# A change to a kernel

A Trainium2 kernel in raw Bass. Each change is traced through the code before it is run; then its result is given, and at the end why.

## The inputs

From the reference program:

~~~python
kernel_name = 'mk_gnn_preln_d1_gnn_r8_7d2c9c'
~~~

The reference program's inputs, by name, type and shape:

~~~text
x: float32 [6250, 128]
src: int32 [100000]
dst: int32 [100000]
edge_type_8: int32 [100000]
node_type_8: int32 [6250]
L0_gnn_Wk: float32 [2, 8, 128, 128]
L0_gnn_Wq: float32 [2, 8, 128, 128]
L0_gnn_Wv: float32 [2, 8, 128, 128]
L0_gnn_Wa: float32 [2, 8, 128, 128]
L0_gnn_pri: float32 [2, 8, 8]
L0_gnn_Watt: float32 [2, 8, 8, 16, 16]
L0_gnn_Wmsg: float32 [2, 8, 8, 16, 16]
L0_gnn_skip: float32 [2, 8]
L0_gnn_ln_g: float32 [2, 128]
L0_gnn_ln_b: float32 [2, 128]
L0_gnn_Wff: float32 [128, 128]
L0_gnn_bff: float32 [128]
~~~

## The kernel

This version passes the check below. Parts that the changes do not touch are left out, as marked.

~~~python
import concourse.bass as bass
from concourse import mybir
from contextlib import ExitStack
F32 = mybir.dt.float32
BF16 = mybir.dt.bfloat16
I32 = mybir.dt.int32
ALU = mybir.AluOpType
ACT = mybir.ActivationFunctionType
AX = mybir.AxisListType
P = 128
N = 6250
E = 100000
D = 128
H = 8
HS = D // H
TN = 8
R = 8
L = 2
NT = 50
NP = NT * P
TT = N // P + TN
# ... lines 22 to 25 left out
U = 3
T = B * G
# ... lines 28 to 44 left out
def constants(nc, sb, sem, weights):
    c = {}
    c["bd"] = [[sb(f"bd{l}_{i}", [P, R, 2 * HS]) for i in range(2)] for l in range(L)]
    c["pri"] = [sb(f"pri{l}", [P, R]) for l in range(L)]
# ... lines 49 to 54 left out
    c["row"] = sb("row_iota", [P, P])
    c["before"] = sb("before", [P, P])
# ... lines 57 to 61 left out
    c["number_i"], c["number"] = sb("number_i", [P, 1], I32), sb("number", [P, 1])
    made, copied = sem("constants_made"), sem("constants_copied")
    with nc.sbuf_tensor("iota_i", [P, P], I32) as iota_i, nc.Block() as block:
# ... lines 65 to 86 left out
        def _(dve):
            dve.wait_ge(made, 9)
            nc.vector.tensor_copy(c["number"][:, :], c["number_i"][:, :]).then_inc(copied, 1)
            nc.vector.tensor_copy(c["row"][:, :], iota_i[:, :]).then_inc(copied, 1)
# ... lines 91 to 101 left out
def edge_lists(nc, c, sem, x, ntype, dst, src, etype, edge_dst, edge_key, unsorted, tab, scratch, weights):
# ... lines 103 to 106 left out
    with ExitStack() as st:
        sb = lambda n, sh, d=F32: st.enter_context(nc.sbuf_tensor(n, sh, d))
# ... lines 109 to 111 left out
        falls, count, one = sb("l_falls", [Q, W]), sb("l_count", [Q, 1]), sb("l_one", [Q, 1])
        type_row, type_f, kind_of = sb("l_type_row", [NT, P], I32), sb("l_type_f", [NT, P]), sb("l_kind_of", [P, NT])
        one_of = sb("l_one_of", [P, TN, NT])
        order = {n: sb(f"l_order_{n}", [P, TN, NT]) for n in ("all", "run", "at")}
        ends_, size, tiles_, upto, shift_ = (sb(f"l_{n}", [P, TN]) for n in ("ends", "size", "tiles", "upto", "shift"))
        size_i = sb("l_size_i", [P, TN], I32)
        place, astray, place_i, part_i = sb("l_place", [P, NT]), sb("l_astray", [P, NT]), sb("l_place_i", [P, NT], I32), sb("l_part_i", [P, NT], I32)
        place_lo = sb("l_place_lo", [P, NT])
        place_hi = sb("l_place_hi", [P, NT])
# ... lines 121 to 127 stand in the diff
            @block.sync
            def _(sp):
                whole = N // P
                sp.wait_ge(s["filled"], 1)
                sp.dma_start(type_row[0:whole, :], ntype[0:whole * P].rearrange("(t p) -> t p", p=P)).then_inc(s["kinds_in"], 16)
                sp.dma_start(type_row[whole:whole + 1, 0:N - whole * P], ntype[whole * P:N].rearrange("(o p) -> o p", o=1)).then_inc(s["kinds_in"], 16)
                for to, of in ((dsts, dst), (srcs, src), (rels, etype)):
                    sp.dma_start(to[0:EVEN, :], of[0:EVEN * W].rearrange("(p w) -> p w", w=W)).then_inc(s["loaded"], 16)
                sp.wait_ge(s["filled"], 5)
                for to, of in ((dsts, dst), (srcs, src), (rels, etype)):
                    sp.dma_start(to[EVEN:full, :], of[EVEN * W:full * W].rearrange("(p w) -> p w", w=W)).then_inc(s["loaded"], 16)
                    sp.dma_start(to[full:full + 1, 0:rest], of[full * W:E].rearrange("(p w) -> p w", p=1)).then_inc(s["loaded"], 16)
                sp.wait_ge(s["loaded"], 144)
                sp.dma_start(edge_dst[1:EP + 1].rearrange("(p w) -> p w", w=W), dsts[:, :]).then_inc(s["stored"], 16)
                sp.dma_start(edge_dst[0:1].rearrange("(p w) -> p w", p=1), lead[:, :]).then_inc(s["stored"], 16)
                sp.wait_ge(s["keyed"], 1)
# ... lines 144 to 150 stand in the diff
                v = nc.vector
                k = [0]
                def then(ins):
                    k[0] += 1
                    ins.then_inc(s["order"], 1)
                    dve.wait_ge(s["order"], k[0])
                def per_kind(a):
                    return a[:, :].rearrange("p (k o) -> p k o", o=1).to_broadcast([P, TN, NT])
                flat = lambda a: a[:, :, :].rearrange("p k t -> p (k t)")
                v.memset(type_row[:, :], TN).then_inc(s["filled"], 1)
                v.memset(dsts[EVEN:Q, :], N).then_inc(s["filled"], 1)
# ... lines 162 to 165 left out
                v.memset(blank_q[:, :, :], 0.0).then_inc(s["filled"], 1)
# ... lines 167 to 169 left out
                then(v.tensor_copy(tab["row_b"][:, :], c["row"][:, :]))
# ... lines 171 to 173 left out
                v.scalar_tensor_tensor(out=srcs[:, :], in0=srcs[:, :], scalar=float(R), in1=rels[:, :],
                                       op0=ALU.mult, op1=ALU.add).then_inc(s["keyed"], 1)
                dve.wait_ge(s["pe"], 1)
                then(v.tensor_copy(kind_of[:, :], ps_kind[:, 0:NT]))
                then(v.tensor_tensor(one_of[:, :, :], kind_of[:, :].rearrange("p (o t) -> p o t", o=1).to_broadcast([P, TN, NT]),
# ... lines 179 to 182 left out
                then(v.tensor_tensor_scan(flat(order["run"]), flat(order["all"]), flat(order["all"]), 0.0, ALU.add, ALU.max))
                then(v.tensor_copy(ends_[:, :], order["run"][:, :, NT - 1]))
# ... lines 185 to 192 left out
                then(v.scalar_tensor_tensor(out=shift_[:, :], in0=shift_[:, :], scalar=float(P), in1=ends_[:, :], op0=ALU.mult, op1=ALU.subtract))
                then(v.tensor_tensor(shift_[:, :], shift_[:, :], size[:, :], ALU.add))
                then(v.tensor_tensor(order["at"][:, :, :], order["run"][:, :, :], order["all"][:, :, :], ALU.subtract))
                then(v.tensor_tensor(order["at"][:, :, :], order["at"][:, :, :], per_kind(shift_), ALU.add))
                then(v.tensor_tensor(flat(order["at"]), flat(order["at"]), ps_before[:, 0:TN * NT], ALU.add))
                then(v.tensor_tensor(order["at"][:, :, :], order["at"][:, :, :], one_of[:, :, :], ALU.mult))
                then(v.reduce_sum(place[:, :], order["at"][:, :, :].rearrange("p k t -> p t k"), axis=AX.X))
                then(v.tensor_scalar(astray[:, :], kind_of[:, :], float(TN), AWAY, ALU.is_equal, ALU.mult))
# ... lines 201 to 206 left out
                then(v.tensor_tensor(tab["at_place"][:, :, :], tab["row_b"][:, :].rearrange("p (o e) -> p o e", o=1).to_broadcast([P, NT, P]),
                                     place_lo[:, :].rearrange("p (t o) -> p t o", o=1).to_broadcast([P, NT, P]), ALU.is_equal))
                then(v.tensor_tensor(tab["in_tile"][:, :, :], tab["row_b"][:, 0:TT].rearrange("p (o e) -> p o e", o=1).to_broadcast([P, NT, TT]),
                                     place_hi[:, :].rearrange("p (t o) -> p t o", o=1).to_broadcast([P, NT, TT]), ALU.is_equal))
                then(v.tensor_scalar(hi_of[:, :], c["row"][:, 0:NT], float(NOWHERE), None, ALU.subtract))
                then(v.tensor_scalar(lo_of[:, :], hi_of[:, :], 0.0, c["number"][:, 0:1], ALU.mult, ALU.add))
                for n, a in enumerate((hi_of, lo_of)):
                    then(v.tensor_tensor(numbers[:, :, n, :], tab["in_tile"][:, :, :],
                                         a[:, :].rearrange("p (t o) -> p t o", o=1).to_broadcast([P, NT, TT]), ALU.mult))
# ... lines 216 to 218 left out
                v.reduce_sum(count[:, :], falls[:, :], axis=AX.X).then_inc(s["counted"], 1)
                then(v.tensor_copy(tile_n[:, :], c["row"][:, 0:TT]))
                then(v.tensor_tensor(reached[:, :, :], tile_n[:, :].rearrange("p (t o) -> p t o", o=1).to_broadcast([P, TT, TN]),
                                     upto[:, :].rearrange("p (o k) -> p o k", o=1).to_broadcast([P, TT, TN]), ALU.is_ge))
                then(v.reduce_sum(kind[:, :], reached[:, :, :], axis=AX.X))
                then(v.tensor_scalar(kind[:, :], kind[:, :], TN - 1.0, None, ALU.min))
                then(v.tensor_copy(tab["tile_type"][:, :], kind[0:1, :]))
                then(v.tensor_tensor(tab["type"][:, :, :], kind[:, :].rearrange("p (t o) -> p t o", o=1).to_broadcast([P, TT, TN]),
                                     c["type_iota"][:, :].rearrange("p (o k) -> p o k", o=1).to_broadcast([P, TT, TN]), ALU.is_equal))
# ... lines 228 to 234 stand in the diff
            def _(pe):
                t = nc.tensor
                pe.wait_ge(s["ready"], 1)
                t.transpose(ps_kind[:, 0:NT], type_f[:, :], c["ident"][0:NT, 0:NT]).then_inc(s["pe"], 1)
                pe.wait_ge(s["ready"], 2)
                kinds = one_of[:, :, :].rearrange("p k t -> p (k t)")
                t.matmul(ps_before[:, 0:TN * NT], c["before"][:, :], kinds, start=True, stop=True)
                t.matmul(ps_all[:, 0:TN * NT], c["ones"][:, :], kinds, start=True, stop=True).then_inc(s["pe"], 1)
                pe.wait_ge(s["ready"], 3)
# ... lines 244 to 251 left out
            def _(act):
                act.wait_ge(s["filled"], 7 + 2 * L)
                with nc.allow_non_contiguous_dma(reason="small weights, once"):
                    for l in range(L):
# ... lines 256 to 260 left out
                        for hd in range(H):
                            nc.scalar.dma_start(c["pri"][l][hd * HS:(hd + 1) * HS, :],
                                                weights["pri"][l, hd:hd + 1, :].to_broadcast([HS, R])).then_inc(c["relations_in"], 16)
                        nc.scalar.dma_start(c["skip"][l][:, :], weights["skip"][l:l + 1, :].to_broadcast([P, TN])).then_inc(c["relations_in"], 16)
# ... lines 265 to 270 left out
def edge_sort(nc, c, sem, edge_dst, edge_key, unsorted, slots):
    s = Signals(sem, "sort")
    C1, C2 = 10, 6
    with ExitStack() as st:
        sb = lambda n, sh, d=F32: st.enter_context(nc.sbuf_tensor(f"s_{n}", sh, d))
        dst, key = sb("dst", [P, T], I32), sb("key", [P, T], I32)
        dstf, number = sb("dstf", [P, T]), sb("number", [P, T])
        after, diag, same = sb("after", [P, P]), sb("diag", [P, P]), sb("same", [P, P])
        zero, count, run = sb("zero", [P, NT]), sb("count", [P, NT]), sb("run", [P, NT])
        col, rank, total, held, place = (sb(n, [P, 1]) for n in ("col", "rank", "total", "held", "place"))
        idx, key_c, to, to1 = (sb(n, [P, 1], I32) for n in ("idx", "key_c", "to", "to1"))
# ... lines 282 to 289 left out
        with nc.Block() as block:
            @block.sync
            def _(sp):
                with where_unsorted(sp):
                    sp.dma_start(dst[:, :], by_edge(edge_dst[1:EP + 1])).then_inc(s["loaded"], 16)
                    sp.dma_start(key[:, :], by_edge(edge_key)).then_inc(s["loaded"], 16)
                    sp.wait_ge(s["dv"], 1)
# ... lines 297 to 299 left out
                    sp.wait_ge(s["dv"], 4 + T * C1 + 3)
# ... lines 301 to 303 left out
            def _(dve):
                v = nc.vector
                def chain(at):
                    k = [0]
                    def then(ins, wait=True):
                        k[0] += 1
                        ins.then_inc(s["dv"], 1)
                        if wait:
                            dve.wait_ge(s["dv"], at + k[0])
                    return then
                with where_unsorted(dve):
# ... lines 315 to 320 left out
                    with dve.Fori(0, T) as t:
# ... lines 322 to 325 left out
                        then(v.tensor_scalar(diag[:, :], c["ident"][:, :], col[:, 0:1], None, ALU.mult))
# ... lines 327 to 329 left out
                        then(v.tensor_tensor(same[:, :], same[:, :], after[:, :], ALU.mult))
# ... lines 331 to 333 left out
                        then(v.tensor_copy(number[:, bass.ds(t, 1)], rank[:, :]))
# ... lines 335 to 341 left out
                    with dve.Fori(0, T) as t:
# ... lines 343 to 346 left out
                        then(v.tensor_copy(rank[:, :], number[:, bass.ds(t, 1)]))
# ... lines 348 to 351 left out
                    v.memset(zero[:, :], 0.0).then_inc(s["dv"], 1)
            @block.tensor
            def _(pe):
                with where_unsorted(pe):
                    with pe.Fori(0, T) as t:
                        pe.wait_ge(s["dv"], t * C1 + 7)
                        nc.tensor.matmul(ps[:, :], c["ones"][:, :], diag[:, :], start=True, stop=True).then_inc(s["pe"], 1)
                    pe.wait_ge(s["dv"], 4 + T * C1 + 1)
                    nc.tensor.matmul(ps1[:, :], c["before"][:, :], run[:, NT - 1:NT], start=True, stop=True).then_inc(s["pe"], 1)
            @block.gpsimd
            def _(pool):
# ... lines 363 to 366 left out
                with where_unsorted(pool):
                    pool.wait_ge(s["slots"], 16)
                    ready()
                    with pool.Fori(0, T) as t:
                        pool.wait_ge(s["dv"], t * C1 + 6)
                        ready()
                        g.indirect_dma_start(out=held[:, :], out_offset=None, in_=slots[:, :], in_offset=at(idx)).then_inc(s["got"], 16)
                        pool.wait_ge(s["dv"], t * C1 + (4 + C1))
                        ready()
                        g.indirect_dma_start(out=slots[:, :], out_offset=at(idx), in_=total[:, :], in_offset=None).then_inc(s["put"], 16)
# ... lines 377 to 380 left out
                    with pool.Fori(0, T) as t:
                        pool.wait_ge(s["dv"], t * C2 + (4 + T * C1 + 4))
                        ready()
                        g.indirect_dma_start(out=held[:, :], out_offset=None, in_=slots[:, :], in_offset=at(idx)).then_inc(s["got"], 16)
                        pool.wait_ge(s["dv"], t * C2 + (4 + T * C1 + 3 + C2))
                        ready()
                        g.indirect_dma_start(out=edge_dst.rearrange("(e o) -> e o", o=1), out_offset=at(to1), in_=idx[:, :],
                                             in_offset=None).then_inc(s["put"], 16)
                        g.indirect_dma_start(out=edge_key.rearrange("(e o) -> e o", o=1), out_offset=at(to), in_=key_c[:, :],
                                             in_offset=None).then_inc(s["put"], 16)
# ... lines 391 to 394 left out
def edge_tables(nc, c, sem, x, edge_dst, edge_key, tab, scratch):
    s = Signals(sem, "tables")
    with ExitStack() as st:
        sb = lambda n, sh, d=F32: st.enter_context(nc.sbuf_tensor(n, sh, d))
        cur, prev, key, lo_i, hi_i = (sb(f"e_{n}", [Q, W], I32) for n in ("cur", "prev", "key", "lo_i", "hi_i"))
# ... lines 400 to 406 left out
        HOTS = 4
        ROUNDS = B // HOTS
        AHEAD = 10
        hot_lo = [sb(f"e_hot_lo{u}", [P, P, G], BF16) for u in range(HOTS)]
        hot_hi = [sb(f"e_hot_hi{u}", [P, NT, G], BF16) for u in range(HOTS)]
        zero_b = sb("e_zero_b", [P, P], BF16)
        zero_rank = sb("e_zero_rank", [P, G], BF16)
        has, pre, tot, run, num, cf = (sb(f"e_{n}", [P, NT]) for n in ("has", "pre", "tot", "run", "num", "cf"))
        n_i = sb("e_n_i", [P, NT], I32)
        slot, slot_i = sb("e_slot", [P, NT]), sb("e_slot_i", [P, NT], I32)
# ... lines 417 to 422 stand in the diff
        ps_slot = st.enter_context(nc.psum_tensor("e_ps_slot", [P, 512], F32))
        LOADS = 2
        TL = TT // LOADS
        x_in = [s[f"x_in{n}"] for n in range(LOADS)]
        tiles_of = lambda a: a.rearrange("p (q k) -> p k q", k=K7)
        with nc.Block() as block:
            @block.sync
            def _(sp):
                sp.dma_start(cur[:, :], edge_dst[1:EP + 1].rearrange("(p w) -> p w", w=W)).then_inc(s["loaded"], 16)
                sp.dma_start(prev[:, :], edge_dst[0:EP].rearrange("(p w) -> p w", w=W)).then_inc(s["loaded"], 16)
                sp.dma_start(key[:, :], edge_key.rearrange("(p w) -> p w", w=W)).then_inc(s["loaded"], 16)
                sp.wait_ge(s["dv"], 12)
                w0_d = scratch["w0"].rearrange("(b s) -> b s", s=NB)
                with nc.allow_non_contiguous_dma(reason="a few words, once"):
                    sp.dma_start(w0_d[:, 0:K7], w0_i[0:Q:2, :]).then_inc(s["stored"], 16)
                    sp.dma_start(w0_d[:, K7:G], w0_i[1:Q:2, :]).then_inc(s["stored"], 16)
                    sp.dma_start(w0_d[:, G:NB], w0_i[0:Q:2, 0:NB - G]).then_inc(s["stored"], 16)
                sp.dma_start(scratch["new"].rearrange("(p w) -> p w", w=K7), new_f[:, :]).then_inc(s["stored"], 16)
                sp.dma_start(scratch["pas"].rearrange("(p w) -> p w", w=K7), pas_f[:, :]).then_inc(s["stored"], 16)
                sp.wait_ge(s["rank16"], 1)
                sp.wait_ge(s["pads"], 2)
                sp.dma_start(scratch["rank16"][0:EP].rearrange("(p w) -> p w", w=W), rank_b[:, :]).then_inc(s["stored"], 16)
                sp.dma_start(scratch["rank16"][EP:EP + G * P].rearrange("(p w) -> p w", w=G), zero_rank[:, :]).then_inc(s["stored"], 16)
                sp.wait_ge(s["stored"], 112)
                sp.dma_start(tab["w0"][:, :], scratch["w0"].rearrange("(p w) -> p w", p=1)).then_inc(s["rows_in"], 16)
                for to, of in ((tab["new"], scratch["new"]), (tab["pass"], scratch["pas"])):
                    sp.dma_start(to[:, :], of.rearrange("(p w) -> p w", p=1).to_broadcast([H, T])).then_inc(s["rows_in"], 16)
                rank_d = scratch["rank16"][0:EP].rearrange("(b g o e) -> g o b e", g=G, e=P, o=1)
                for g in range(G):
                    sp.dma_start(tab["ranks"][g * H:(g + 1) * H, :, :], rank_d[g].to_broadcast([H, B, P])).then_inc(s["lrb_in"], 16)
                sp.wait_ge(s["rows_in"], 48)
                for n in range(LOADS):
                    part = slice(n * TL, (n + 1) * TL)
                    sp.wait_ge(x_in[n], 16 * TL)
                    sp.dma_start(scratch["rows"][n * TL * P:(n + 1) * TL * P, :].rearrange("(t p) d -> p t d", p=P), tab["x"][:, part, :]).then_inc(s["stored"], 16)
                sp.wait_ge(s["stored"], 112 + 16 * LOADS)
                sp.wait_ge(s["lrb_in"], 16 * G)
            @block.vector
            def _(dve):
                v = nc.vector
                n = [0]
                def did(ins):
                    ins.then_inc(s["dv"], 1)
                    n[0] += 1
                def then(ins):
                    did(ins)
                    dve.wait_ge(s["dv"], n[0])
                dve.wait_ge(s["loaded"], 48)
                did(v.tensor_tensor(start[:, :], cur[:, :], prev[:, :], ALU.not_equal))
                did(v.tensor_copy(keyf[:, :], key[:, :]))
                did(v.tensor_scalar(lo_i[:, :], cur[:, :], P - 1, None, ALU.bitwise_and))
                then(v.tensor_scalar(hi_i[:, :], cur[:, :], 7, None, ALU.arith_shift_right))
                did(v.tensor_copy(lo[:, :], lo_i[:, :]))
                did(v.tensor_copy(hi[:, :], hi_i[:, :]))
                then(v.tensor_tensor_scan(cid[:, :], start[:, :], start[:, :], 0.0, ALU.add, ALU.max))
                dve.wait_ge(s["pe"], 1)
                then(v.tensor_scalar(cid[:, :], cid[:, :], ps_s[0:Q, 0:1], -1.0, ALU.add, ALU.add))
                c3 = cid[:, :].rearrange("p (k e) -> p k e", e=P)
                r3 = rank[:, :].rearrange("p (k e) -> p k e", e=P)
                s3 = start[:, :].rearrange("p (k e) -> p k e", e=P)
                did(v.tensor_copy(w0_i[:, :], c3[:, :, 0]))
                then(v.tensor_tensor(r3, c3, c3[:, :, 0:1].to_broadcast([Q, K7, P]), ALU.subtract))
                then(v.tensor_scalar(new_f[:, :], s3[:, :, 0], -BIG, None, ALU.mult))
                v.tensor_copy(rank_b[:, :], rank[:, :]).then_inc(s["rank16"], 1)
                did(v.scalar_tensor_tensor(out=pas_f[:, :], in0=r3[:, :, P - 1], scalar=-BIG, in1=new_f[:, :],
                                           op0=ALU.mult, op1=ALU.add))
                then(v.tensor_copy(row_of[:, :, :], c["row"][:, :].rearrange("p (r o) -> p r o", o=1).to_broadcast([P, P, G])))
                dve.wait_ge(s["pe"], 2)
                did(v.tensor_copy(tiles_of(tab["key"][:, 0:T]), ps_t[0][:, 0:K7, 0:Q]))
                dve.wait_ge(s["pe"], 4)
                then(v.tensor_copy(tiles_of(hi_t[:, :]), ps_t[0][:, 0:K7, 0:Q]))
                dve.wait_ge(s["lows"], 1)
                def hots(b, u, i):
                    if i is not None:
                        dve.wait_ge(s["counted"], b - HOTS + 1)
                    v.tensor_tensor(hot_lo[u][:, :, :], row_of[:, :, :],
                                    lo_t[:, bass.ds(b * G, G)].rearrange("p (o g) -> p o g", o=1).to_broadcast([P, P, G]),
                                    ALU.is_equal).then_inc(s["hot"], 1)
                    v.tensor_tensor(hot_hi[u][:, :, :], row_of[:, 0:NT, :],
                                    hi_t[:, bass.ds(b * G, G)].rearrange("p (o g) -> p o g", o=1).to_broadcast([P, NT, G]),
# ... lines 503 to 511 left out
                did(v.tensor_copy(num[:, :], n_i[:, :]))
                dve.wait_ge(s["pe"], 5)
                did(v.tensor_copy(pre[:, :], ps_s[:, 64:64 + NT]))
# ... lines 515 to 521 left out
                then(v.tensor_tensor(pre[:, :], pre[:, :], has[:, :], ALU.mult))
                then(v.tensor_tensor(slot[:, :], cf[:, :], pre[:, :], ALU.add))
                then(v.tensor_copy(slot_i[:, :], slot[:, :]))
                did(v.tensor_scalar(part_i[:, :], slot_i[:, :], P - 1, None, ALU.bitwise_and))
                then(v.tensor_scalar(slot_i[:, :], slot_i[:, :], 7, None, ALU.arith_shift_right))
                did(v.tensor_copy(slot_lo[:, :], part_i[:, :]))
                then(v.tensor_scalar(slot_hi[:, :], slot_i[:, :], float(NOWHERE), None, ALU.subtract))
                for k, a in enumerate((slot_hi, slot_lo)):
                    v.tensor_tensor(slots[:, :, k, :], tab["in_tile"][:, :, :],
                                    a[:, :].rearrange("p (t o) -> p t o", o=1).to_broadcast([P, NT, TT]), ALU.mult).then_inc(s["slots"], 1)
# ... lines 532 to 543 stand in the diff
                nc.scalar.activation(tiles_of(lo_t[:, :]), ps_t[1][:, 0:K7, 0:Q], ACT.Copy).then_inc(s["lows"], 1)
            @block.tensor
            def _(pe):
                t = nc.tensor
                pe.wait_ge(s["dv"], 7)
                t.matmul(ps_s[0:Q, 0:1], c["before"][0:Q, 0:Q], cid[:, W - 1:W], start=True, stop=True).then_inc(s["pe"], 1)
                for i, a in enumerate((keyf, lo, hi)):
                    pe.wait_ge(s["dv"], (7, 7, 14)[i])
                    for k in range(K7):
                        last = t.transpose(ps_t[i % 2][:, k, 0:Q], a[:, k * P:(k + 1) * P], c["ident"][0:Q, 0:Q])
                    last.then_inc(s["pe"], 1)
                pe.wait_ge(s["filled"], 1)
                t.matmul(ps_h[:, :], zero_b[:, :], zero_b[:, 0:NT], start=True, stop=False)
                def count(b, u):
                    pe.wait_ge(s["hot"], b * 2 + 2)
                    for g in range(G):
                        last = t.matmul(ps_h[:, :], hot_lo[u][:, :, g], hot_hi[u][:, :, g], start=False, stop=False)
                    last.then_inc(s["counted"], 1)
                with pe.Fori(0, ROUNDS) as i:
                    for u in range(HOTS):
                        count(i * HOTS + u, u)
                t.matmul(ps_h[:, :], zero_b[:, :], zero_b[:, 0:NT], start=False, stop=True).then_inc(s["counted"], 1)
                pe.wait_ge(s["dv"], 16)
                t.matmul(ps_s[:, 64:64 + NT], c["before"][:, :], has[:, :], start=True, stop=True)
                t.matmul(ps_s[:, 128:128 + NT], c["ones"][:, :], has[:, :], start=True, stop=True).then_inc(s["pe"], 1)
                pe.wait_ge(s["slots"], 2)
                for i in range(NT):
                    last = t.matmul(ps_slot[:, 0:2 * TT], tab["at_place"][:, i, :], slots[:, i, :, :].rearrange("p a t -> p (a t)"),
                                    start=i == 0, stop=i == NT - 1)
                last.then_inc(s["pe"], 1)
            @block.gpsimd
            def _(pool):
                g = nc.gpsimd
                g.memset(zero_b[:, :], 0.0).then_inc(s["filled"], 1)
                g.iota(n_i[:, :], [[P, NT]], base=0, channel_multiplier=1).then_inc(s["filled"], 1)
                g.memset(zero_rank[:, :], 0.0).then_inc(s["pads"], 1)
                g.memset(tab["key"][:, T:T + U * G], 0).then_inc(s["pads"], 1)
                for i in range(TT):
                    if i >= AHEAD:
                        pool.wait_ge(s["counted"], i - AHEAD + 1)
                    g.indirect_dma_start(out=tab["x"][:, i, :], out_offset=None, in_=x[:, :], in_offset=bass.IndirectOffsetOnAxis(ap=tab["id"][:, i:i + 1], axis=0),
                                         bounds_check=N - 1, oob_is_err=False).then_inc(x_in[i // TL], 16)
# ... lines 586 to 588 left out
def node_stage(nc, c, s, own, spent, l, tab, scratch, acc, weights, out):
    first, last = l == 0, l == L
    KV, NQ, AG = 3, 3, 8
    ABOUT = 4
    GROUPS = -(-NT // ABOUT)
    HALF_R = R * 2 * HS
    kv_put, q_put, ag_in = own["kv_put"], own["q_put"], own["ag_in"]
    def count(signals, at, times):
        turns = len(signals)
        before = l if signals is not ag_in else l - 1
        return 16 * (before * len(range(at % turns, TT, turns)) + times)
    with ExitStack() as st:
        sb = lambda n, sh, d=F32: st.enter_context(nc.sbuf_tensor(f"n{l}_{n}", sh, d))
# ... lines 602 to 611 left out
        if not first:
            al, by_type, gates = sb("al", [P, TT]), sb("by_type", [P, TT, TN]), sb("gates", [P, TN])
            skip, gain, shift = c["skip"][l - 1], c["gain"][l - 1], c["shift"][l - 1]
            agg = sb("agg", [P, NT, D])
            ag = [sb(f"ag{u}", [P, D]) for u in range(AG)]
# ... lines 617 to 620 left out
        if not last:
# ... lines 622 to 625 left out
            q_sb = [sb(f"q_sb{u}", [P, D]) for u in range(NQ)]
            kv = [sb(f"kv{u}", [P, R, 2, D]) for u in range(KV)]
        else:
            wff, bff = sb("wff", [P, D]), sb("bff", [P, D])
            gain_in, shift_in = sb("gain_in", [P, D]), sb("shift_in", [P, D])
            y = [sb(f"y{u}", [P, D]) for u in range(NQ)]
# ... lines 632 to 638 left out
        with nc.Block(no_gpsimd_drain=True) as block:
            @block.sync
            def _(sp):
# ... lines 642 to 644 left out
                if not first:
                    a_d = scratch["agg"].rearrange("(p t) d -> p t d", t=NT)
                    for k in range(GROUPS):
                        n = min(ABOUT, NT - k * ABOUT)
                        sp.wait_ge(s["agg_a" if k % 2 else "agg_v"], k // 2 + 1)
                        load(a_d[:, k * ABOUT:k * ABOUT + n, :], agg[:, k * ABOUT:k * ABOUT + n, :], s["agg_out"])
                if last:
                    load(gain_in[:, :], weights["ln_g"][l - 2:l - 1, :].to_broadcast([P, D]), s["w_small"])
                    load(shift_in[:, :], weights["ln_b"][l - 2:l - 1, :].to_broadcast([P, D]), s["w_small"])
                    load(bff[:, :], weights["bff"].rearrange("(o d) -> o d", o=1).to_broadcast([P, D]), s["w_small"])
                    load(wff[:, :], weights["Wff"], s["w_small"])
                    load(xr[:, :, :], scratch["rows"].rearrange("(t p) d -> p t d", p=P), s["xr"])
            @block.vector
            def _(dve):
# ... lines 659 to 666 stand in the diff
                        v.tensor_copy(agg[:, k * ABOUT:k * ABOUT + n, :].rearrange("p g d -> p (g d)"), wide[:, k % 4, 0:n * D]).then_inc(s["agg_v"], 1)
                    dve.wait_ge(s["gates"], 1)
                    v.tensor_tensor(by_type[:, :, :], tab["type"][:, :, :],
                                    gates[:, :].rearrange("p (o t) -> p o t", o=1).to_broadcast([P, TT, TN]), ALU.mult).then_inc(s["by_type"], 1)
                    dve.wait_ge(s["by_type"], 1)
                    v.reduce_sum(al[:, :], by_type[:, :, :], axis=AX.X).then_inc(s["al"], 1)
                    dve.wait_ge(s["al"], 1)
                if last:
                    dve.wait_ge(s["w_small"], 16 * 4)
                if not last:
                    dve.wait_ge(c["relations_in"], 16 * 3 * (H + 1) * L)
                    v.tensor_scalar(pri[:, :], pri[:, :], float(HS) ** -0.5, None, ALU.mult).then_inc(s["pri"], 1)
                    dve.wait_ge(s["pri"], 1)
                    v.tensor_tensor(bd[0][:, :, :], bd[0][:, :, :],
                                    pri[:, :].rearrange("p (r o) -> p r o", o=1).to_broadcast([P, R, 2 * HS]),
                                    ALU.mult).then_inc(s["built"], 1)
# ... lines 683 to 701 left out
                def residual(i):
                    v.tensor_tensor(h[:, i, :], h[:, i, :], gain_in[:, :], ALU.mult).then_inc(s["h_gain"], 1)
# ... lines 704 to 711 left out
                def mix(i):
                    u = i % 2
                    dve.wait_ge(s["differ"], i + 1)
                    v.scalar_tensor_tensor(out=h[:, i, :], in0=act_out[u][:, :], scalar=al[:, i:i + 1], in1=h[:, i, :],
                                           op0=ALU.mult, op1=ALU.add).then_inc(s["mix"], 1)
# ... lines 717 to 730 left out
                def inverses(k):
# ... lines 732 to 734 left out
                    if first:
                        dve.wait_ge(s["rstd"], k + 1)
                        v.scalar_tensor_tensor(out=off[:, four], in0=mean_var[:, four, 0], scalar=-1.0, in1=rstd[:, four],
                                               op0=ALU.mult, op1=ALU.mult).then_inc(s["off"], 1)
                def normalise(i):
                    dve.wait_ge(s["rstd"], i // 4 + 1)
                    v.tensor_scalar(h[:, i, :], h[:, i, :], mean_var[:, i, 0:1], rstd[:, i:i + 1],
                                    ALU.subtract, ALU.mult).then_inc(s["norm"], 1)
                def flags(k):
# ... lines 744 to 748 left out
                    v.tensor_scalar(of[:, :, 1:P], of[:, :, 1:P], -BIG, None, ALU.mult).then_inc(s["flag_ends"], 1)
                def rows_out(i, q):
                    if q == 2:
                        dve.wait_ge(s["rel"], i + 1)
                        if i >= KV:
                            dve.wait_ge(kv_put[i % KV], count(kv_put, i, i // KV))
                    v.tensor_copy(kv[i % KV][:, :, :, q * 32:(q + 1) * 32].rearrange("p r a f -> p a r f"),
                                  wide[:, q, :].rearrange("p (a r f) -> p a r f", a=2, r=R)).then_inc(s["kv_v"], 1)
                def result(i):
# ... lines 758 to 760 left out
                    if i >= NQ:
                        dve.wait_ge(q_put[i % NQ], count(q_put, i, i // NQ))
                    dve.wait_ge(s["biased"], i + 1)
                    v.tensor_tensor(y[i % NQ][:, :], ps_out[:, 0:D], xr[:, i, 0:D], ALU.add).then_inc(s["y"], 1)
# ... lines 765 to 800 left out
            def _(act):
                a = nc.scalar
                if not first:
                    for k in range(1, GROUPS, 2):
                        n = min(ABOUT, NT - k * ABOUT)
                        act.wait_ge(s["sums_t"], k + 1)
                        a.activation(agg[:, k * ABOUT:k * ABOUT + n, :].rearrange("p g d -> p (g d)"), wide[:, k % 4, 0:n * D], ACT.Copy).then_inc(s["agg_a"], 1)
# ... lines 808 to 834 left out
                def rows_out(i, q):
                    if q == 0:
                        act.wait_ge(s["rel"], i + 1)
                        if i >= KV:
                            act.wait_ge(kv_put[i % KV], count(kv_put, i, i // KV))
                    a.activation(kv[i % KV][:, :, :, q * 32:(q + 1) * 32].rearrange("p r a f -> p a r f"),
                                 wide[:, q, :].rearrange("p (a r f) -> p a r f", a=2, r=R), ACT.Copy).then_inc(s["kv_a"], 1)
# ... lines 842 to 846 left out
                def queries_out(i):
                    if i >= NQ:
                        act.wait_ge(q_put[i % NQ], count(q_put, i, i // NQ))
                    act.wait_ge(s["qkv"], i + 1)
                    a.activation(q_sb[i % NQ][:, :], ps_out[:, 2 * P:3 * P], ACT.Copy).then_inc(s["q_sb"], 1)
# ... lines 852 to 870 left out
            def _(pe):
# ... lines 872 to 880 left out
                def turn_sums(i):
                    pe.wait_ge(ag_in[i % AG], count(ag_in, i, i // AG + 1))
                    if i >= 1:
                        pe.wait_ge(s["ag_t"], i)
                    t.transpose(ps_ag[:, 0:P], ag[i % AG][:, :], c["ident"][:, :]).then_inc(s["ag_ps"], 1)
# ... lines 886 to 896 left out
                def project(i):
                    pe.wait_ge(s["ht"], i + 1)
                    pe.wait_ge(s["w_of"], i + 1)
                    if i >= 1:
                        pe.wait_ge(s["kv_t"], i)
                        pe.wait_ge(s["q_sb"], i)
# ... lines 903 to 935 left out
                        turn_rows(i + 2)
                    if real(i + 10) and not first:
                        turn_sums(i + 10)
                    if real(i + 1) and last:
                        finish(i + 1)
                over(step)
            @block.gpsimd
            def _(pool):
                g = nc.gpsimd
# ... lines 945 to 966 stand in the diff
                                         bounds_check=N - 1, oob_is_err=False).then_inc(q_put[i % NQ], 16)
                if not first:
                    for i in range(AG - 1):
                        gather(i)
                def step(i):
                    if real(i + 9 + AG) and not first:
                        gather(i + 9 + AG)
                    if real(i):
                        if last:
# ... lines 976 to 981 left out
                for u in range(NQ):
                    pool.wait_ge(q_put[u], count(q_put, u, len(range(u, TT, NQ))))
                if not last:
                    for u in range(KV):
                        pool.wait_ge(kv_put[u], count(kv_put, u, len(range(u, TT, KV))))
# ... lines 987 to 994 left out
def edge_stage(nc, c, s, rows_in, spent, l, tab, scratch, acc, weights):
    q_in = [s[f"q_in{u}"] for u in range(2)]
    ranks_in = [s[f"ranks_in{u}"] for u in range(2)]
    EARLY = 8
    with ExitStack() as st:
        sb = lambda n, sh, d=F32: st.enter_context(nc.sbuf_tensor(f"g{l}_{n}", sh, d))
# ... lines 1001 to 1010 left out
        before, joint, coeff, add = (sb(n, [H, G]) for n in ("before", "joint", "coeff", "add"))
        below, grown, part, share = (sb(n, [H, 2, G]) for n in ("below", "grown", "part", "share"))
        whole = sb("whole", [H, G])
        seam = sb("seam", [GH, P + 1], BF16)
        same = sb("same", [GH, P + 1], BF16)
# ... lines 1016 to 1033 left out
        def windows(engine, regs, b, g):
# ... lines 1035 to 1037 left out
            return engine.snap(regs[g], min_val=0, max_val=N)
        with nc.Block(no_gpsimd_drain=True) as block:
            @block.sync
            def _(sp):
                spent.clear(sp)
                regs = [sp.alloc_register(f"sp_window{l}_{k}") for k in range(G)]
                def ranks(b):
                    of = scratch["rank16"][FIRST[b] * P:FIRST[b + 1] * P].rearrange("(o w) -> o w", o=1)
                    sp.dma_start(rank_row[:, 0:SIZES[b] * P], of.to_broadcast([P, SIZES[b] * P])).then_inc(ranks_in[b % 2], 16)
                def batch(b):
                    if b >= 2:
                        sp.wait_ge(s["spread"], GROUP[b - 1])
                    for g in range(SIZES[b]):
                        w = windows(sp, regs, b, g)
                        sp.dma_start(qw[b % 2][:, g, :], scratch["q"][bass.ds(w, P), :]).then_inc(q_in[b % 2], 16)
# ... lines 1053 to 1060 left out
            def _(pool):
                g_ = nc.gpsimd
                def batch(b):
                    for g in range(SIZES[b]):
# ... lines 1065 to 1067 left out
                        g_.indirect_dma_start(out=rows[b % U][:, g, :], out_offset=None, in_=scratch["kv"][:, :],
                                              in_offset=bass.IndirectOffsetOnAxis(ap=tab["key"][:, at:at + 1], axis=0)).then_inc(rows_in[2 * (b % U) + (g >= EARLY)], 16)
                over(batch, 0)
            @block.vector
            def _(dve):
                v = nc.vector
                def one_hot(b):
# ... lines 1075 to 1079 left out
                    v.tensor_tensor(hot_t[b % 2][:, 0:n, :].rearrange("p g e -> p (g e)"), rank_row[:, 0:n * P], number_ps.to_broadcast([P, n * P]),
                                    ALU.is_equal).then_inc(s["hot_t"], 1)
                def products(b, k):
# ... lines 1083 to 1089 left out
                    v.tensor_tensor(half, half, ps_q[(GROUP[b] + k) % 2][:, 0:len(four), :], ALU.mult).then_inc(s["prod"], 1)
# ... lines 1091 to 1095 left out
                def of_tiles(a, rows_):
                    return c["tile_mask"][0:rows_, :].rearrange("p (o g) -> p o g", o=1).to_broadcast([rows_, 2, G]), \
                        a[0:rows_, 0:P:P - 1].rearrange("p (a o) -> p a o", o=1).to_broadcast([rows_, 2, G])
                def own_maxima(b):
# ... lines 1100 to 1108 left out
                    v.tensor_tensor(ends[0:m, 0:2, :], mask, two, ALU.mult).then_inc(s["ends"], 1)
                def own_shares(b):
                    m = SIZES[b] * H
                    dve.wait_ge(s["exp_t"], b + 1)
                    v.tensor_tensor_scan(upto[0:m, :], same[0:m, 0:P], exp_t[0:m, :], 0.0, ALU.mult, ALU.add).then_inc(s["chain"], 1)
# ... lines 1114 to 1117 left out
                    v.tensor_tensor(ends[0:m, 2:4, :], mask, two, ALU.mult).then_inc(s["ends"], 1)
                    v.reciprocal(inverse[0:m, :], total[0:m, :]).then_inc(s["chain"], 1)
                    dve.wait_ge(s["chain"], b * CHAIN + 5)
                    v.tensor_tensor(alpha[0:m, :], exp_t[0:m, :], inverse[0:m, :], ALU.mult).then_inc(s["alpha"], 1)
# ... lines 1122 to 1133 left out
                def joined_sums(b):
                    at, n = FIRST[b], SIZES[b]
                    dve.wait_ge(s["grown"], b + 1)
                    v.scalar_tensor_tensor(out=coeff[:, 0:n], in0=tab["pass"][:, at:at + n], scalar=0.0, in1=grown[:, 0, 0:n], op0=ALU.is_equal, op1=ALU.mult).then_inc(s["chain"], 1)
                    v.scalar_tensor_tensor(out=add[:, 0:n], in0=tab["pass"][:, at:at + n], scalar=0.0, in1=grown[:, 1, 0:n], op0=ALU.is_lt, op1=ALU.max).then_inc(s["chain"], 1)
                    v.tensor_tensor(part[:, 1, 0:n], grown[:, 1, 0:n], first_sum[:, 0:n], ALU.mult).then_inc(s["chain"], 1)
                    dve.wait_ge(s["chain"], b * CHAIN + 10)
                    v.tensor_tensor(add[:, 0:n], add[:, 0:n], last_sum[:, 0:n], ALU.mult).then_inc(s["chain"], 1)
                    dve.wait_ge(s["chain"], b * CHAIN + 12)
                    v.tensor_tensor_scan(sums_of[:, at + 1:at + 1 + n], coeff[:, 0:n], add[:, 0:n], sums_of[:, at:at + 1],
                                         ALU.mult, ALU.add).then_inc(s["chain"], 1)
                    dve.wait_ge(s["chain"], b * CHAIN + 13)
                    v.tensor_tensor(part[:, 0, 0:n], grown[:, 0, 0:n], sums_of[:, at:at + n], ALU.mult).then_inc(s["chain"], 1)
# ... lines 1147 to 1151 left out
                    v.tensor_tensor(share[:, :, 0:n], part[:, :, 0:n], whole[:, 0:n].rearrange("p (o g) -> p o g", o=1).to_broadcast([H, 2, n]),
                                    ALU.mult).then_inc(s["share"], 1)
                def gains(b, k):
# ... lines 1155 to 1159 left out
                    v.tensor_tensor(gained[q % 2][:, 0:len(four)], ps_sum[q % 2][:, 0:len(four), 0], scale[b % 2][:, 1, four[0]:four[-1] + 1],
                                    ALU.mult).then_inc(s["gained"], 1)
                def messages(b):
# ... lines 1163 to 1165 left out
                    v.tensor_tensor(half, half, alpha_ps[:, 0:n * H].rearrange("p (g h o) -> p g h o", h=H, o=1).to_broadcast([P, n, H, HS]),
                                    ALU.mult).then_inc(s["message"], 1)
# ... lines 1168 to 1201 left out
                v.tensor_copy(number_ps, c["number"][:, :]).then_inc(s["zeroed"], 1)
# ... lines 1203 to 1333 left out
                        pe.wait_ge(s["share"], mid + 1)
                        t.matmul(scale_ps[:, 0:2 * SIZES[mid]], c["head_of_feature"][:, :], share[:, :, 0:SIZES[mid]], start=True, stop=True).then_inc(s["scale_ps"], 1)
                over(step, 2)
CHAIN = 16
def gnn(nc: bass.Bass, x, src, dst, edge_type_8, node_type_8, Wk, Wq, Wv, Wa, pri, Watt, Wmsg, skip, ln_g, ln_b,
        Wff, bff, out):
    weights = dict(Wk=Wk, Wq=Wq, Wv=Wv, Wa=Wa, pri=pri, Watt=Watt, Wmsg=Wmsg, skip=skip, ln_g=ln_g, ln_b=ln_b,
                   Wff=Wff, bff=bff)
    dram = lambda n, sh, d=F32: nc.dram_tensor(n, sh, d, kind="Internal").ap()
# ... lines 1343 to 1349 stand in the diff
        c = constants(nc, sb, sem, weights)
        tab = dict(key=sb("edge_key_sb", [P, T + U * G], I32), tile_type=sb("tile_type", [1, TT], I32),
                   seam=sb("seam_flags", [GH, B, P + 1], BF16),
                   w0=sb("window_starts_sb", [1, B * NB], I32), new=sb("tile_new_sb", [H, T], BF16),
                   id=sb("node_id", [P, TT], I32), slot=sb("node_slot", [P, TT], I32), sum_row=sb("node_sum_row", [P, TT], I32), type=sb("node_type", [P, TT, TN], BF16))
        tab["pass"] = sb("tile_pass_sb", [H, T], BF16)
        unsorted = sb("unsorted", [1, 1], I32)
        tab["h"] = sb("node_h", [P, TT, D])
        early = ExitStack()
        tab["x"] = early.enter_context(nc.sbuf_tensor("node_x", [P, TT, D], F32))
        tab["ranks"] = early.enter_context(nc.sbuf_tensor("tile_ranks", [GH, B, P], BF16))
        places = ExitStack()
        tab["row_b"] = places.enter_context(nc.sbuf_tensor("row_b", [P, P], BF16))
        tab["at_place"] = places.enter_context(nc.sbuf_tensor("at_place", [P, NT, P], BF16))
        tab["in_tile"] = places.enter_context(nc.sbuf_tensor("in_tile", [P, NT, TT], BF16))
        edge_lists(nc, c, sem, x, node_type_8, dst, src, edge_type_8, edge_dst, edge_key, unsorted, tab, scratch, weights)
        edge_sort(nc, c, sem, edge_dst, edge_key, unsorted, dram("dst_slots", [NP, 1]))
        edge_tables(nc, c, sem, x, edge_dst, edge_key, tab, scratch)
        places.close()
        own = lambda name, count: [sem(f"{name}{k}") for k in range(count)]
        put = dict(kv_put=own("nodes_kv_put", 3), q_put=own("nodes_q_put", 3), ag_in=own("nodes_ag_in", 8))
        nodes, edges = Signals(sem, "nodes"), Signals(sem, "edges")
        acc = None
        for l in range(L):
            node_stage(nc, c, nodes, put, edges, l, tab, scratch, acc, weights, out)
            if l == 0:
                early.close()
                acc = sb("acc", [P, NP])
            edge_stage(nc, c, edges, own(f"edges{l}_rows_in", 2 * U), nodes, l, tab, scratch, acc, weights)
        node_stage(nc, c, nodes, put, edges, L, tab, scratch, acc, weights, out)
_INS = ["x", "src", "dst", "edge_type_8", "node_type_8"] + ["L0_gnn_" + n for n in (
    "Wk", "Wq", "Wv", "Wa", "pri", "Watt", "Wmsg", "skip", "ln_g", "ln_b", "Wff", "bff")]
def kernel(**inputs):
# ... lines 1383 to 1391 left out
    out = nc.dram_tensor("out_nodes", (N, D), F32, kind="ExternalOutput").ap()
# ... lines 1393 to 1395 left out
~~~

## The check

Each version is built for the chip and then run in the instruction-level simulator with its race detector on. The run must end, and the outputs must be finite and agree with the reference within bounds. A version can fail by a data race, a semaphore race, a deadlock, NaN or inf, wrong values, a read of memory that it has not written, or a refusal by the build. The simulator fills memory that was never written with NaN and refuses most reads of bytes that still belong to an earlier tile.

## Change 1, to the kernel above

~~~diff
--- before.py
+++ after.py
@@ -121,7 +121,7 @@
         reached, kind, tile_n = sb("l_reached", [P, TT, TN]), sb("l_kind", [P, TT]), sb("l_tile_n", [P, TT])
         hi_of, lo_of = sb("l_hi_of", [P, NT], BF16), sb("l_lo_of", [P, NT], BF16)
         numbers = sb("l_numbers", [P, NT, 2, TT], BF16)
-        id_f = sb("l_id_f", [P, TT])
+        id_f, trash = sb("l_id_f", [P, TT]), sb("l_trash", [P, 1])
         blank_q = sb("l_blank_q", [P, 1, D])
         ps, ps_kind, ps_before, ps_all, ps_id = pb("l_ps", [1, 1]), pb("l_ps_kind", [P, 512]), pb("l_ps_before", [P, 512]), pb("l_ps_all", [P, 512]), pb("l_ps_id", [P, 512])
         with nc.Block() as block:
@@ -144,7 +144,7 @@
                 sp.dma_start(edge_key.rearrange("(p w) -> p w", w=W), srcs[:, :]).then_inc(s["stored"], 16)
                 sp.wait_ge(s["stored"], 48)
                 sp.dma_start(prev[:, :], edge_dst[0:EP].rearrange("(p w) -> p w", w=W)).then_inc(s["prev_in"], 16)
-                sp.dma_start(scratch["q"].rearrange("(p t) d -> p t d", t=NT), blank_q[:, :, :].to_broadcast([P, NT, D])).then_inc(s["stored"], 16)
+                sp.dma_start(scratch["q"][0:NP, :].rearrange("(p t) d -> p t d", t=NT), blank_q[:, :, :].to_broadcast([P, NT, D])).then_inc(s["stored"], 16)
                 sp.wait_ge(s["stored"], 64)
             @block.vector
             def _(dve):
@@ -228,7 +228,8 @@
                 dve.wait_ge(s["pe"], 3)
                 then(v.tensor_scalar(id_f[:, :], ps_id[:, 0:TT], float(P), float(P * NOWHERE), ALU.mult, ALU.add))
                 then(v.tensor_tensor(id_f[:, :], id_f[:, :], ps_id[:, TT:2 * TT], ALU.add))
-                then(v.tensor_copy(tab["id"][:, :], id_f[:, :]))
+                then(v.tensor_scalar(trash[:, :], c["number"][:, :], float(N), None, ALU.add))
+                then(v.tensor_scalar(tab["id"][:, :], id_f[:, :], trash[:, 0:1], None, ALU.min))
                 dve.wait_ge(s["summed"], 1)
                 then(v.tensor_copy(unsorted[:, :], ps[:, :]))
             @block.tensor
@@ -417,6 +418,7 @@
         slot_lo, slot_hi, part_i = sb("e_slot_lo", [P, NT], BF16), sb("e_slot_hi", [P, NT], BF16), sb("e_part_i", [P, NT], I32)
         slots = sb("e_slots", [P, NT, 2, TT], BF16)
         slot_f, away_f, sum_f = (sb(f"e_{n}", [P, TT]) for n in ("slot_f", "away_f", "sum_f"))
+        trash = sb("e_trash", [P, 1])
         ps_t = [st.enter_context(nc.psum_tensor(f"e_ps_t{u}", [P, K7 + 1, P], F32)) for u in range(2)]
         ps_h = st.enter_context(nc.psum_tensor("e_ps_h", [P, NT], F32))
         ps_s = st.enter_context(nc.psum_tensor("e_ps_s", [P, 256], F32))
@@ -532,12 +534,13 @@
                 dve.wait_ge(s["pe"], 6)
                 then(v.tensor_scalar(slot_f[:, :], ps_slot[:, 0:TT], float(P), float(P * NOWHERE), ALU.mult, ALU.add))
                 then(v.tensor_tensor(slot_f[:, :], slot_f[:, :], ps_slot[:, TT:2 * TT], ALU.add))
-                did(v.tensor_copy(tab["slot"][:, :], slot_f[:, :]))
+                then(v.tensor_scalar(trash[:, :], c["number"][:, :], float(NP), None, ALU.add))
+                did(v.tensor_scalar(tab["slot"][:, :], slot_f[:, :], trash[:, 0:1], None, ALU.min))
                 then(v.tensor_scalar(away_f[:, :], ps_slot[:, 0:TT], 0.0, AWAY, ALU.is_ge, ALU.mult))
                 then(v.scalar_tensor_tensor(out=sum_f[:, :], in0=ps_slot[:, TT:2 * TT], scalar=float(NT), in1=away_f[:, :], op0=ALU.mult, op1=ALU.add))
                 then(v.tensor_scalar(slot_f[:, :], ps_slot[:, 0:TT], float(NOWHERE), None, ALU.add))
                 then(v.tensor_tensor(sum_f[:, :], sum_f[:, :], slot_f[:, :], ALU.add))
-                did(v.tensor_copy(tab["sum_row"][:, :], sum_f[:, :]))
+                did(v.tensor_scalar(tab["sum_row"][:, :], sum_f[:, :], float(NP - 1), None, ALU.min))
             @block.scalar
             def _(act):
                 act.wait_ge(s["pe"], 3)
@@ -659,8 +662,6 @@
                 v = nc.vector
                 regs = [[dve.alloc_register(f"dve_kind{l}_{u}{k}") for k in range(4)] for u in range(3)]
                 if not first:
-                    for u in range(AG):
-                        v.memset(ag[u][:, :], 0.0).then_inc(s["blank"], 1)
                     for k in range(0, GROUPS, 2):
                         n = min(ABOUT, NT - k * ABOUT)
                         dve.wait_ge(s["sums_t"], k + 1)
@@ -945,22 +946,18 @@
                 at = lambda ap, i: bass.IndirectOffsetOnAxis(ap=ap[:, i:i + 1], axis=0)
                 def gather(i):
                     if i == 0:
-                        pool.wait_ge(s["blank"], AG)
                         pool.wait_ge(s["agg_out"], 16 * GROUPS)
                     if i >= AG:
                         pool.wait_ge(s["ag_ps"], i - AG + 1)
-                    g.indirect_dma_start(out=ag[i % AG][:, :], out_offset=None, in_=scratch["agg"][:, :], in_offset=at(tab["sum_row"], i),
-                                         bounds_check=NP - 1, oob_is_err=False).then_inc(ag_in[i % AG], 16)
+                    g.indirect_dma_start(out=ag[i % AG][:, :], out_offset=None, in_=scratch["agg"][:, :], in_offset=at(tab["sum_row"], i)).then_inc(ag_in[i % AG], 16)
                 def put_q(i):
                     pool.wait_ge(s["q_sb"], i + 1)
-                    g.indirect_dma_start(out=scratch["q"][:, :], out_offset=at(tab["slot"], i), in_=q_sb[i % NQ][:, :], in_offset=None,
-                                         bounds_check=NP - 1, oob_is_err=False).then_inc(q_put[i % NQ], 16)
+                    g.indirect_dma_start(out=scratch["q"][:, :], out_offset=at(tab["slot"], i), in_=q_sb[i % NQ][:, :], in_offset=None).then_inc(q_put[i % NQ], 16)
                 def put_kv(i):
                     pool.wait_ge(s["kv_a"], 2 * i + 2)
                     pool.wait_ge(s["kv_v"], 2 * i + 2)
                     g.indirect_dma_start(out=scratch["kv"].rearrange("(n r) d -> n (r d)", r=R), out_offset=at(tab["id"], i),
-                                         in_=kv[i % KV][:, :, :, :].rearrange("p r a d -> p (r a d)"), in_offset=None,
-                                         bounds_check=N - 1, oob_is_err=False).then_inc(kv_put[i % KV], 16)
+                                         in_=kv[i % KV][:, :, :, :].rearrange("p r a d -> p (r a d)"), in_offset=None).then_inc(kv_put[i % KV], 16)
                 def put_out(i):
                     pool.wait_ge(s["y"], i + 1)
                     g.indirect_dma_start(out=out[:, :], out_offset=at(tab["id"], i), in_=y[i % NQ][:, :], in_offset=None,
@@ -1343,7 +1340,7 @@
     edge_dst, edge_key = dram("edge_dst", [EP + 1], I32), dram("edge_key", [EP], I32)
     scratch = dict(w0=dram("window_starts", [B * NB], I32), agg=dram("node_agg", [NP, D]), rank16=dram("edge_rank16", [EP + G * P], BF16), new=dram("tile_new", [T], BF16),
                    pas=dram("tile_pass", [T], BF16), rows=dram("node_rows", [TT * P, D]),
-                   q=dram("node_q", [NP, D]), kv=dram("node_kv", [N * R, 2 * D]))
+                   q=dram("node_q", [NP + P, D]), kv=dram("node_kv", [(N + P) * R, 2 * D]))
     with ExitStack() as st:
         sb = lambda n, s, d=F32: st.enter_context(nc.sbuf_tensor(n, s, d))
         sem = lambda n: st.enter_context(nc.semaphore(n))
~~~

### Trace

1. The hunks, in order.
   - `edge_lists`: new SBUF `l_trash`, [P, 1] F32.
   - The blank fill of `scratch["q"]` is limited to rows `0:NP`.
   - `tab["id"]` becomes `min(id_f, trash)` with trash = number + N; one more `s["order"]` increment.
   - `edge_tables`: new `e_trash`; `tab["slot"]` becomes `min(slot_f, NP + p)`; one more `s["dv"]` increment; `tab["sum_row"]` is capped at NP - 1.
   - `node_stage` vector: the eight memsets of `ag` and their `s["blank"]` increments go.
   - `node_stage` pool: the wait on `s["blank"]` goes; `gather`, `put_q` and `put_kv` lose `bounds_check`/`oob_is_err`.
   - DRAM: `q` grows to NP + P = 6528 rows, and `kv` to (N + P)·R = 6378·8 rows.

2. Legality and space. The additions are 4 bytes per partition in two stages, so no sum is needed. `v.tensor_scalar(tab["id"][:, :], id_f[:, :], trash[:, 0:1], None, ALU.min)` has an F32 input, an F32 [P, 1] scalar and an I32 output, all at partition 0. The Trainium skill's VectorE page allows a [P, 1] scalar read per partition. The earlier `lo_of` line already takes `c["number"][:, 0:1]` that way. Closed.

3. Is `trash` ready when read? A same-engine read after write is not safe by itself, but `then` waits on the new count: `dve.wait_ge(s["order"], k[0])`, and in the other stage `dve.wait_ge(s["dv"], n[0])`. `c["number"]` is written in `constants`, an earlier Block. Closed by those waits.

4. Do the extra counts disturb absolute waits? The printed waits on tables' `dv` are 12 on sync and 7, 7, 7, 14 and 16 on tensor. All are met by increments issued before the new line, which follows `dve.wait_ge(s["pe"], 6)`. `order` is printed only inside `then`, which counts for itself. Closed.

5. Values of the pads. A place with no node gets 0 from both `numbers` columns, so `id_f` = 0·P + P·NOWHERE + 0. The old code relied on that being past N - 1. Now it becomes N + p, that is 6250 on partition 0 to 6377 on partition 127. A real id is at most 6249 and is unchanged. `slot` for a pad becomes 6400 + p, up to 6527, inside the 6528 rows. Within one DMA the 128 trash rows are distinct. The x gather and `put_out` keep `bounds_check=N - 1`, and 6250 and up is still skipped there.

6. Is `sum_row` in range? For a pad `ps_slot` is 0, so `is_ge` adds AWAY, and the min gives 6399. A real row lo·NT + hi is at most 127·50 + 49 = 6399. The store to `a_d` covers all 50 tiles by groups of 4, the last with 2, and `pool.wait_ge(s["agg_out"], 16 * GROUPS)` waits for all of it. So row 6399 is written before it is read, and repeated reads do not conflict. Whether `acc` holds something finite in that column lies in omitted lines; the old stage already turned and stored that column.

7. Are the removed memsets needed? They gave skipped rows a value. Every index is now in range, so each gather writes all [P, D] of `ag[i % AG]`. The transpose waits on `ag_in`, and reuse waits on `s["ag_ps"]`. The printed increments and the printed wait on `blank` go together. Closed.

8. Do readers reach the trash rows? Windows read `scratch["q"][bass.ds(w, P), :]` with w ≤ N, so the last row is 6377, below 6400. The `kv` gathers go by edge key, and real sources are below N. Row N·R would need a key from source N; the printed pad memset of N is for `dsts`, and the fill of `srcs` is not shown. No reader of the trash is seen. The blank fill does not need to cover it.

9. Are writes of trash rows by different DMAs ordered? Each `put_kv(i)` whose tile has a pad at partition p writes row N + p, so two such tiles write the same 2048 words of DRAM. Previously those rows were skipped, and all scatters named distinct rows.
   - `put_kv(i)` waits for `kv_a` and `kv_v` at 2i + 2. Those copies wait for `kv_put[i % KV]`, which covers put i - 3. So put 55 comes after put 52.
   - Between put 55 and puts 54 or 53 there is no wait: they use other `kv` buffers and other semaphores (55 % 3 = 1, 54 % 3 = 0, 53 % 3 = 2).
   - `put_q` has the same ring, `NQ` = 3, waited for in `queries_out`.
   - Both are on the GpSimd queue. The Trainium skill's DMA page says that two DMAs on one engine or queue are not ordered, and that the completion semaphore is the only ordering.

10. Do neighbouring tiles really share pad partitions? TT = 48 + 8 = 56 tiles hold 7168 places for 6250 nodes, so there are 918 pads. Types take whole tiles, each with its last tile filled from partition 0. With eight about equal types, a type has about 781 nodes: 6 full tiles and about 13 nodes, or 6 tiles when it has at most 768. Full use of 56 needs every type above 768. If, say, two types fall short, 54 tiles are used and tiles 54 and 55 are all pads; `kind` is clamped by `TN - 1.0`, so those tiles keep a type. Then put 54 and put 55 both write rows 6250..6377 of the `kv` view and 6400..6527 of `q`. With only one spare tile, 55 still overlaps the pads of 54, the last type's partly filled tile. The draw itself is not printed, but nearly any draw gives such a pair.

11. Does the wait at the end help? `pool.wait_ge(kv_put[u], ...)` comes after all puts are issued. It orders the stage with the next one, not put 54 with put 55. The data are never read, so the values stay right; the conflict is write against write. A detector that follows the actual rows reports it. One that treats a queue's scatters as ordered, or ignores their rows, would not. The old code's unordered scatters into one tensor fit a detector that follows actual rows, because the rows were distinct.

12. Weighing. Values, ranges, counts and the `ag` removal all hold. The one fault is the shared trash rows of `kv` and `q`, written by up to three scatters in flight with no semaphore between them, first met in layer 0's `node_stage` at the trailing pad tiles. The forecast is a data race, with a real chance of passing if the detector does not resolve scattered rows.

Verdict before the run: it fails with a data race (chance of passing: 40 in 100).

### Result

The version failed with a data race.

~~~text
RaceCondition: Single-core race (core 0)
WRITE(node_q) without proper synchronization with prior op WRITE(node_q) that updates nodes_q_put1 to 288, but this WRITE only waited on nodes_q_put1 >= 272. Both are SDMA packets (numbered per (queue, engine) ring, over the whole run, in the order their producers registered them): prior is packet #160 on SWDGE queue 0 (qPoolDynamic) engine 8; current is packet #162 on SWDGE queue 0 (qPoolDynamic) engine 8: same ring (engine 8), but no packet from #160 up to (not including) #162 carries DMB or WB, and a bit on the later packet itself orders nothing before it. Remedy: DMB or WB on the earlier p [cut]
Prior Instruction I-4888 :  PL DMACopy out=[dt.float32@node_q_set:[[128, 6528], [1, 128]]] in=[dt.float32@n0_q_sb1_set:[[128, 128], [1, 128]], dt.int32@node_slot_set+52:[[56, 128], [1, 1]], R[Pool_last_index_4886]] queue=qPoolDynamic mode=Copy oob_is_err=True cce_op=AluOpType.bypass single_packet=False ant_dge_precooked=False  update:S[nodes_q_put1]+=16
Current Instruction I-4897 :  PL DMACopy out=[dt.float32@node_q_set:[[128, 6528], [1, 128]]] in=[dt.float32@n0_q_sb2_set:[[128, 128], [1, 128]], dt.int32@node_slot_set+53:[[56, 128], [1, 1]], R[Pool_last_index_4895]] queue=qPoolDynamic mode=Copy oob_is_err=True cce_op=AluOpType.bypass single_packet=False ant_dge_precooked=False  update:S[nodes_q_put2]+=16
~~~

## Trying a fix

Step 9 found it. The message (cut after "Remedy") shows prior `node_slot_set+52`, raising `nodes_q_put1` to 288, and current `node_slot_set+53`, ordered only past 272, put 49. Both write shared pad rows of `node_q`; `node_kv` has the same slip. Trash rows must differ across the three-buffer ring.

~~~diff
--- before.py
+++ after.py
@@ -229,6 +229,7 @@
                 then(v.tensor_scalar(id_f[:, :], ps_id[:, 0:TT], float(P), float(P * NOWHERE), ALU.mult, ALU.add))
                 then(v.tensor_tensor(id_f[:, :], id_f[:, :], ps_id[:, TT:2 * TT], ALU.add))
-                then(v.tensor_scalar(trash[:, :], c["number"][:, :], float(N), None, ALU.add))
-                then(v.tensor_scalar(tab["id"][:, :], id_f[:, :], trash[:, 0:1], None, ALU.min))
+                for u in range(3):
+                    then(v.tensor_scalar(trash[:, :], c["number"][:, :], float(N + u * P), None, ALU.add))
+                    then(v.tensor_scalar(tab["id"][:, u:TT:3], id_f[:, u:TT:3], trash[:, 0:1], None, ALU.min))
                 dve.wait_ge(s["summed"], 1)
                 then(v.tensor_copy(unsorted[:, :], ps[:, :]))
@@ -535,6 +536,7 @@
                 then(v.tensor_scalar(slot_f[:, :], ps_slot[:, 0:TT], float(P), float(P * NOWHERE), ALU.mult, ALU.add))
                 then(v.tensor_tensor(slot_f[:, :], slot_f[:, :], ps_slot[:, TT:2 * TT], ALU.add))
-                then(v.tensor_scalar(trash[:, :], c["number"][:, :], float(NP), None, ALU.add))
-                did(v.tensor_scalar(tab["slot"][:, :], slot_f[:, :], trash[:, 0:1], None, ALU.min))
+                for u in range(3):
+                    then(v.tensor_scalar(trash[:, :], c["number"][:, :], float(NP + u * P), None, ALU.add))
+                    then(v.tensor_scalar(tab["slot"][:, u:TT:3], slot_f[:, u:TT:3], trash[:, 0:1], None, ALU.min))
                 then(v.tensor_scalar(away_f[:, :], ps_slot[:, 0:TT], 0.0, AWAY, ALU.is_ge, ALU.mult))
                 then(v.scalar_tensor_tensor(out=sum_f[:, :], in0=ps_slot[:, TT:2 * TT], scalar=float(NT), in1=away_f[:, :], op0=ALU.mult, op1=ALU.add))
@@ -1341,5 +1343,5 @@
     scratch = dict(w0=dram("window_starts", [B * NB], I32), agg=dram("node_agg", [NP, D]), rank16=dram("edge_rank16", [EP + G * P], BF16), new=dram("tile_new", [T], BF16),
                    pas=dram("tile_pass", [T], BF16), rows=dram("node_rows", [TT * P, D]),
-                   q=dram("node_q", [NP + P, D]), kv=dram("node_kv", [(N + P) * R, 2 * D]))
+                   q=dram("node_q", [NP + 3 * P, D]), kv=dram("node_kv", [(N + 3 * P) * R, 2 * D]))
     with ExitStack() as st:
         sb = lambda n, s, d=F32: st.enter_context(nc.sbuf_tensor(n, s, d))
~~~

Pads of tile i now use block i % 3, so neighbouring puts name distinct rows, and put i follows put i - 3 through the buffer waits. The last `q` row is 6783 of 6784. Counts grow only after the printed absolute waits. The open risk is the value of `NOWHERE`, which is not printed: P * NOWHERE must exceed 6783, or pads share rows. A fault hidden in the new `ag` gathers is the other risk; passing is likelier. Chance of passing: 81 in 100.

The patched version passed the check.

The pass confirms that three trash blocks per table, with put i behind put i - 3 through the buffer waits, end the reported race. It cures the fault with no added wait between the scatters (the new `then` lines wait only on the vector engine's own counts) and keeps the change's aim, at 256 more rows in `node_q` and 2048 in `node_kv`. The `kv` half was never reported or tested alone, and `NOWHERE` stays unprinted. The patched version was not run on a chip. No other place to mend shows.

## Why change 1 failed

A write after an earlier write is not ordered within one ring, and nothing is ordered across DMA engines. The Trainium skill's DMA page leaves the completion semaphore as the ordering. The ring of `NQ` = 3 buffers supplies that order to put i - 3 only.

Before, `bounds_check=NP - 1, oob_is_err=False` skipped the pads, and `put_kv` had the like with `N - 1`.

On a chip no result would likely change: the windows read `q` rows up to 6377 only, so the raced rows are never read. Only the checker objects.

The trace in hindsight. Step 9 decided it, and it holds: it worked the case out on `kv` and named `q` as having the same ring.

The counts 918, 2048, 6399 and 6377 recompute. Step 10 rested on a guess about type sizes; its example of tiles 54 and 55 is conditional, and the reported pair comes earlier. Step 5 rested on the omitted value of `NOWHERE`, step 6 also on that of `AWAY`, step 8 on the omitted fill of `srcs`.

The result, together with the pass of the patched version, settles step 11's doubt: this checker follows the rows that a scatter writes and does not treat two scatters' writes to the same rows as ordered by their one queue. The `kv` race was not reported separately; the patched version spreads its trash rows in the same way.

To carry over. When skipped scatter rows are redirected to trash rows, check that the trash index is distinct across all scatters that can be in flight together, not only within one DMA; one queue does not order them.
